# A change to a kernel

A Trainium2 kernel in raw Bass. Each change is traced through the code before it is run; then its result is given, and at the end why.

## The inputs

From the reference program:

~~~python
kernel_name = 'mk_macaron_d1_jaxref_r8_c379bd'
_drawn_inputs = setup_inputs
def setup_inputs(seed: int=0):
    np.random.seed(seed)
    _w = jnp.asarray
    def _L0_attn_setup():
        import jax, jax.numpy as jnp
        import numpy as np
        import math
        DIM = 128
        NUM_HEADS = 16
        HEAD_DIM = DIM // NUM_HEADS
        MAX_BIAS = 8.0
        SCALE = HEAD_DIM ** (-0.5)
        def _alibi_slopes(n):
            def pow2(n):
                start = 2.0 ** (-2.0 ** (-(math.log2(n) - 3)))
                return [start * start ** i for i in range(n)]
            if math.log2(n).is_integer():
                return pow2(n)
            c = 2 ** math.floor(math.log2(n))
            return pow2(c) + _alibi_slopes(2 * c)[0::2][:n - c]
        def _rotate_half(t):
            t1, t2 = jnp.split(t, 2, axis=-1)
            return jnp.concatenate([-t2, t1], axis=-1)
        key = jax.random.key(seed)
        k1, k2, k3, k4 = jax.random.split(key, 4)
        B, N, C = (2, 256, DIM)
        x = jax.random.normal(k1, (B, N, C), dtype=jnp.float32)
        qkv_w = jax.random.normal(k2, (3 * C, C), dtype=jnp.float32) * C ** (-0.5)
        proj_w = jax.random.normal(k3, (C, C), dtype=jnp.float32) * C ** (-0.5)
        proj_b = jax.random.normal(k4, (C,), dtype=jnp.float32) * 0.01
        slopes = jnp.asarray(np.array(_alibi_slopes(NUM_HEADS), dtype=np.float32))
        return {'x': x, 'qkv_w': qkv_w, 'proj_w': proj_w, 'proj_b': proj_b, 'slopes': slopes}
    _L0_attn_in = _L0_attn_setup()
    def _L0_ffn_setup():
        import jax, jax.numpy as jnp
        import numpy as np
        D = 128
        F = 352
        E = 8
        TOP_K = 2
        key = jax.random.key(seed)
        ks = jax.random.split(key, 6)
        std = 0.02
        x = jax.random.normal(ks[0], (2, 256, D), dtype=jnp.float32)
        router_w = jax.random.normal(ks[1], (D, E), dtype=jnp.float32) * std
        w1 = jax.random.normal(ks[2], (E, D, F), dtype=jnp.float32) * std
        v1 = jax.random.normal(ks[3], (E, D, F), dtype=jnp.float32) * std
        w2 = jax.random.normal(ks[4], (E, F, D), dtype=jnp.float32) * std
        bias = jnp.zeros((D,), dtype=jnp.float32)
        return {'x': x, 'router_w': router_w, 'w1': w1, 'v1': v1, 'w2': w2, 'bias': bias}
    _L0_ffn_in = _L0_ffn_setup()
    _d = {'L0_attn_x': _L0_attn_in['x'], 'L0_attn_qkv_w': _L0_attn_in['qkv_w'], 'L0_attn_proj_w': _L0_attn_in['proj_w'], 'L0_attn_proj_b': _L0_attn_in['proj_b'], 'L0_attn_slopes': _L0_attn_in['slopes'], 'L0_ffn_router_w': _L0_ffn_in['router_w'], 'L0_ffn_w1': _L0_ffn_in['w1'], 'L0_ffn_v1': _L0_ffn_in['v1'], 'L0_ffn_w2': _L0_ffn_in['w2'], 'L0_ffn_bias': _L0_ffn_in['bias']}
    _x0 = _d['L0_attn_x']
    _d['L0_attn_x'] = jax.random.normal(jax.random.fold_in(jax.random.key(seed), 1), (8, 256, 128), dtype=_x0.dtype)
    del _x0
    return _d
def setup_inputs(seed=0):
    import zlib
    import numpy as np
    out = dict(_drawn_inputs(seed))
    spreads = {'L0_ffn_bias': (0.0, 0.1)}
    factors = {'L0_attn_proj_b': 5.756,
     'L0_ffn_router_w': 8.0,
     'L0_ffn_w1': 8.0,
     'L0_ffn_v1': 8.0,
     'L0_ffn_w2': 8.0}
    for name, (base, spread) in spreads.items():
        noise = np.random.default_rng([zlib.crc32(name.encode()), seed]).standard_normal(out[name].shape)
        drawn = base * np.exp(spread * noise) if base else spread * noise
        out[name] = jnp.asarray(drawn.astype(out[name].dtype))
    for name, factor in factors.items():
        out[name] = (out[name] * factor).astype(out[name].dtype)
    return out
~~~

## The kernel

This version passes the check below. Parts that the changes do not touch are left out, as marked.

~~~python
from contextlib import ExitStack
import concourse.bass as bass
from concourse import mybir
F32 = mybir.dt.float32
F32R = mybir.dt.float32r
BF16 = mybir.dt.bfloat16
U32 = mybir.dt.uint32
I32 = mybir.dt.int32
ALU = mybir.AluOpType
ACT = mybir.ActivationFunctionType
AX = mybir.AxisListType
B, N, D = 8, 256, 128
P = 128
TB = N // P
NT = B * TB
H, HD = 16, 8
# ... lines 17 to 40 left out
PAIRS = [(0, 0), (1, 0), (2, 0), (0, 1), (1, 1), (0, 2)]
SPREAD = P // HD
FAR = len(PAIRS)
# ... lines 44 to 48 left out
S2_ROWS = P
S1_ROWS = S2_ROWS - 2
VW = 32
RING = 3
CQ, CK, CV, CP, CR, CEND = 0, 128, 256, 384, 512, 520
GROUP_OF = [FIRST_G[p] + i // GS for p in range(3) for i in range(NB[p])]
SLOT = [GS * (FIRST_G[p] + i // GS) % XB + i % GS for p in range(3) for i in range(NB[p])]
LANDED = [16 * SLOT[:n + 1].count(SLOT[n]) for n in range(sum(NB))]
BEFORE = [max((m for m in range(n) if SLOT[m] == SLOT[n]), default=None) for n in range(sum(NB))]
GROUP = [[n for n in range(sum(NB)) if GROUP_OF[n] == g] for g in range(sum(NGS))]
NEXT = {GROUP[g][min(1, len(GROUP[g]) - 1)]: g + 1 for g in range(sum(NGS) - 1) if g + 1 != FIRST_G[1]}
CHUNKS = [(4, 4), (2, 8)]
ROUTED = [CHUNKS[0][1], SPLIT, CHUNKS[1][1]]
S1_SLOTS = [1, 1, 2, 2, 0, 1, 1, 2, 2, 2, 1, 1, 0, 0, 0, 0]
S1_LATE = [0, 0, 0, 1, 1, 1, 2, 2, 2, 2, 2, 2, 1, 0, 0, 0]
def s1_units(b, s):
    slots = S1_LATE if b == 1 else S1_SLOTS
    return range(sum(slots[:s]), sum(slots[:s + 1]))
# ... lines 67 to 73 stand in the diff
    first = [0] * 16 + [0, 1, 2, 4, 5, 6, 8, 9, 10, 12, 13, 14, 16]
    return range(first[n], first[n + 1]) if 16 <= n < 28 else range(0)
def near_parts(n):
    at = [2, 3, 4, 5, 9, 10, 11, 12, 16, 17, 18, 19, 20, 21, 22, 23]
    return [at.index(n)] if n in at else []
def macaron(nc, x, small_w, w1, v1, w2, ffn_bias, proj_b, slopes, ident, dist, dist_t, rope, expert_ids,
            far, ones_rows, out):
    ctx = ExitStack()
    with ctx:
        ctx.enter_context(nc.allow_low_precision(reason="exact splits"))
        def sb(name, shape, dt=F32):
            return ctx.enter_context(nc.sbuf_tensor(name, shape, dt))
# ... lines 86 to 94 left out
        stage = sb("stage", [P, RING * TB * 4 * N])
# ... lines 96 to 99 left out
        probs = stage[:, :].rearrange("p (g k h n) -> p g k h n", g=RING, k=TB, h=4)
# ... lines 101 to 103 left out
        qk_rows = sb("qk_rows", [P, 2 * RING, H, N], BF16)
        qs, ks = [qk_rows[:, i] for i in range(RING)], [qk_rows[:, RING + i] for i in range(RING)]
        qk_f = qk_rows[:, :, :, :].rearrange("p a h n -> p (a h n)").bitcast(F32)
        xn1 = qk_f[:, 6096:6096 + (NT - DT) * 2 * XW].rearrange("p (t k w) -> p t k w", t=NT - DT, k=2)
        xn0 = qk_f[:, 9200:9200 + DT * D].rearrange("p (t d) -> p t d", t=DT)
        zero_rows1 = qk_f[:, 10224:10224 + ZR * XW].rearrange("p (z w) -> p z w", w=XW)
        xT1 = [qk_f[:, 512 * i:512 * i + 512] for i in range(2)]
        vaug = sb("vaug", [P, RING, TB, H, HD + 1])
# ... lines 112 to 117 left out
        lev = sb("lev", [P, 3, 2, N], BF16)
        far_l = lev[0:H, :, 0, :]
# ... lines 120 to 128 left out
        rc = cut(0, 2 * N).rearrange("p (s n) -> p s n", s=2)
        rsn = cut(512, 2 * N).rearrange("p (s n) -> p s n", s=2)
# ... lines 131 to 134 left out
        grow = cut(2304, 2 * TB * D).rearrange("p (k t d) -> p k t d", k=2, t=TB)
        xn2_again = cut(2816, 2 * TB * XW).rearrange("p (s t w) -> p s t w", s=2, t=TB)
        dgel = [cut(2312 + 512 * i, 512) for i in range(2)]
        dhid = [cut(776 + 512 * i, 512) for i in range(3)] + [vaug[:, :, :, :, :].rearrange("p r t h d -> p (r t h d)")[:, 0:512]]
        rc_e = stage[:, 2048:2560].rearrange("p (s n) -> p s n", s=2)
        rsn_e = stage[:, 2560:3072].rearrange("p (s n) -> p s n", s=2)
        xT_e = stage[:, 3072:3328]
        xnat_e = stage[:, 3328:3584].rearrange("p (t d) -> p t d", t=TB)
        late = stage[:, 0:NT * 2 * D].rearrange("p (b k t d) -> p b k t d", b=B, k=2, t=TB)
        dest = sb("dest", [P, sum(NB)], U32)
        oT_l = qk_f[:, 10240:10752]
        xT_l = qk_f[:, 10752:11008]
# ... lines 147 to 152 stand in the diff
        slope_col = sb("slope_col", [H, 1])
        ids = sb("ids", [P, 1, E])
        bst = sb("bst", [P, NT, 6])
        mv = sb("mv", [P, NT, 2])
        rstd = sb("rstd", [P, NT])
        nmr = sb("nmr", [P, NT])
        mhalf = sb("mhalf", [P, 4])
        top = sb("top", [P, NT, 8])
        ix = sb("ix", [P, 4, 8], U32)
        ixf = sb("ixf", [P, 4, 2])
        oh = sb("oh", [P, 2, NT, E], BF16)
        sel = sb("sel", [P, 2, 4, E])
# ... lines 165 to 167 left out
        run.append(qk_f[:, 7168:7168 + 2 * E].rearrange("p (i e) -> p i e", i=2))
# ... lines 169 to 180 left out
        zero_rows2 = qk_f[:, 4096:4096 + (ZG + 1) * XW].rearrange("p (z w) -> p z w", w=XW)
# ... lines 182 to 191 left out
        tables = [Table(qk_f[:, 1024:2048]), Table(scr[:, 0:1024]), Table(qk_f[:, 6144:7168])]
# ... lines 193 to 196 left out
        bank = [ctx.enter_context(nc.psum_tensor(f"bank{i}", [P, 512], F32)) for i in range(8)]
# ... lines 198 to 200 left out
        psS1, psS2, psO, psD, psA = bank[5:7], bank[0:3], bank[3], bank[4], bank[7]
# ... lines 202 to 212 left out
        zero_done = sem("zero_done")
        slope_done, near_step, far_step, far_clean = (sem(n) for n in ("slope_done", "near_step", "far_step", "far_clean"))
        far_out, bias_added, half_done = sem("far_out"), sem("bias_added"), sem("half_done")
        LNS = ("f1", "at", "f2")
# ... lines 217 to 223 left out
        xT_done = [sem(f"xT_done_{w}") for w in LNS]
# ... lines 225 to 238 left out
        v_full_at, v_copied, qk_full, cos_done, sin_done = (sem(n) for n in (
            "v_full_at", "v_copied", "qk_full", "cos_done", "sin_done"))
        split_step = sem("split_step")
        stack_landed = sems("stack_landed", RING)
# ... lines 243 to 266 left out
        def _(sp):
# ... lines 268 to 283 left out
            for k, (f, w) in enumerate(FCH):
# ... lines 285 to 334 left out
                    sp.wait_ge(y_stored[s], stored_count(s, FIRST[p] + NB[p] - 1))
                for b in batches:
                    sp.dma_start(late[:, b], pairs(p, b)).then_inc(late_landed[b], 16)
            def results(batches):
                for b in batches:
                    sp.wait_ge(comb[1], (b + 1) * 4)
                    sp.dma_start(out_v[b], xres[:, b * TB:(b + 1) * TB, :]).then_inc(stored, 16)
            def between_blocks(n):
                if n == 0:
                    sp.wait_ge(wu_lo_done, 1)
                    sp.dma_start(far_v, far).then_inc(far_landed, 16)
                if n == 5:
# ... lines 347 to 355 stand in the diff
                            sp.wait_ge(far_out, 16)
                        far_in(i, n - at)
                if 10 <= n < 15:
                    stack_level(0, (0, 0, 0, 1, 1)[n - 10], (0, 1, 2, 0, 1)[n - 10])
                if n == 15:
                    stack_level(0, 2, 0)
                if 20 <= n < 25:
                    stack_level(1, (0, 0, 0, 1, 1)[n - 20], (0, 1, 2, 0, 1)[n - 20])
                if n == 25:
                    stack_level(1, 2, 0)
            def far_in(i, level):
                for dst, at, kind in ((ks[i], FAR, level), (qs[i], FAR, 6), (qs[i], FAR + 3, 3 + level), (ks[i], FAR + 3, 7)):
                    sp.dma_start(dst[at + level:at + level + SPREAD * (FARS - 1) + 1:SPREAD, :, :],
                                 bass.AP(d_far.tensor, kind * H * FV, [[NEAR, FARS], [FV, H], [1, N]])
                                 ).then_inc(stack_landed[i], 16)
            def pairs(r, b):
                return yp[r][b * 2 * N:(b + 1) * 2 * N, :].rearrange("(k t p) d -> p k t d", k=2, p=P)
            def stack_level(b, level, i):
                if level == 0 and i == 0 and b >= RING:
                    sp.wait_ge(s2_full, 16 * (b - RING + 1))
                if i == 0:
                    sp.wait_ge(split_step, b * 5 + (2, 4, 5)[level])
                for s, dst in ((0, qs[b % RING]), (1, ks[b % RING])):
                    t = [t for t, pair in enumerate(PAIRS) if pair[s] == level][i]
                    sp.dma_start(dst[t::SPREAD, :, :], lev[:, level, s, :]).then_inc(stack_landed[b % RING], 16)
# ... lines 381 to 384 left out
            for b in range(B):
                if b == 0:
                    sp.dma_start(grow, pairs(0, 2)).then_inc(g_landed, 16)
                    for level in range(3):
                        far_in(2, level)
                if b == 0:
                    grow_in(3)
                if b == 1:
                    grow_in(4)
                if b >= 2 and b + 4 < B:
                    grow_in(b + 4)
                if b + 2 < B:
                    for level in range(3):
# ... lines 398 to 404 stand in the diff
            results(range(SPLIT, B))
            sp.wait_ge(stored, B * 16)
        @block.gpsimd
        def _(pool):
            def rstd_of(w, c, first_tile, tiles):
                t = slice(first_tile, first_tile + tiles)
                pool.wait_ge(mean_done[w], (c + 1) * tiles)
                nc.gpsimd.tensor_scalar(rstd[:, t], mv[:, t, 1], EPS, None, ALU.add).then_inc(eps_done[w], 1)
                nc.gpsimd.tensor_scalar(nmr[:, t], mv[:, t, 0], -1.0, None, ALU.mult).then_inc(eps_done[w], 1)
                pool.wait_ge(eps_done[w], 2 * c + 2)
                nc.gpsimd.tensor_tensor(rstd[:, t], rstd[:, t], mhalf[:, 0:tiles], ALU.pow).then_inc(rstd_done[w], 1)
                pool.wait_ge(rstd_done[w], c + 1)
                nc.gpsimd.tensor_tensor(nmr[:, t], nmr[:, t], rstd[:, t], ALU.mult).then_inc(nmr_done[w], 1)
            def scatter(r, c, src, landed, tiles=None, places=(0, 1)):
# ... lines 419 to 422 left out
                for t in tiles or range(c * T, (c + 1) * T):
                    for k in places:
                        nc.gpsimd.indirect_dma_start(
                            out=xs[p][:, :], out_offset=bass.IndirectOffsetOnAxis(ap=pos[:, k, t:t + 1], axis=0),
                            in_=src(t, k), in_offset=None).then_inc(landed, 16)
# ... lines 428 to 430 left out
                nc.gpsimd.indirect_dma_start(
                    out=yp[PHASE[n]][:, :], out_offset=bass.IndirectOffsetOnAxis(ap=dest[:, n:n + 1], axis=0),
                    in_=ysb[:, n % YS, :], in_offset=None).then_inc(y_stored[n % YS], 16)
            def number_pairs(b):
                if b >= 2:
                    pool.wait_ge(scat2[b % 2], 64 * (b // 2))
                for k in range(2):
                    nc.gpsimd.iota(xn2_twice(b, k)[:, :, D].bitcast(U32), [[P, TB]], base=b * 2 * N + k * N, channel_multiplier=1
                                   ).then_inc(numbers_at, 1)
            def copy_again(b):
                pool.wait_ge(xn_done[2], 2 * b + 2)
# ... lines 442 to 448 stand in the diff
                    nc.gpsimd.tensor_tensor(r, r, rs_, ALU.add).then_inc(split_step, 1)
                elif step == 1:
                    pool.wait_ge(split_step, b * 5 + 2)
                    nc.gpsimd.tensor_tensor(r, r, lev[:, 0], ALU.subtract).then_inc(split_step, 1)
                else:
                    pool.wait_ge(split_step, b * 5 + 4)
                    nc.gpsimd.tensor_tensor(lev[:, 2], r, lev[:, 1], ALU.subtract).then_inc(split_step, 1)
            def zero_scatter(p, parts=(0, 1)):
                r, zeros = min(p, 1), zero_rows2 if p else zero_rows1
                pool.wait_ge(zstep[r], 18 if p == 2 else 9)
                pool.wait_ge(numbered, 4 if p else 3)
# ... lines 460 to 500 left out
            for r in range(2):
                nc.gpsimd.iota(run[r][:, 0, :], [[REG, E]], base=0, channel_multiplier=0,
                               allow_small_or_imprecise_dtypes=True).then_inc(pool_const, 1)
            nc.gpsimd.memset(tab_e[:, :, :], 0).then_inc(pool_const, 1)
            nc.gpsimd.memset(tab_r[:, :, :], 0).then_inc(pool_const, 1)
            nc.gpsimd.iota(thr[:, :, :], [[REG, E], [P, 16]], base=0, channel_multiplier=0,
                           allow_small_or_imprecise_dtypes=True).then_inc(pool_const, 1)
            nc.gpsimd.iota(ig[:, :], [[1, GS * max(NGS)]], base=0, channel_multiplier=0,
                           allow_small_or_imprecise_dtypes=True).then_inc(pool_const, 1)
            nc.gpsimd.iota(tri8[:, :, :], [[1, E], [-1, E]], base=0, channel_multiplier=0,
                           allow_small_or_imprecise_dtypes=True).then_inc(pool_const, 1)
# ... lines 512 to 519 stand in the diff
            nc.gpsimd.tensor_scalar(slope8[:, :], slope8[:, :], 8.0, None, ALU.mult).then_inc(slope_done, 1)
            nc.gpsimd.memset(far_rows[:, :, :], 0.0).then_inc(far_clean, 1)
            for i in range(2):
                nc.gpsimd.memset(near[i][:, :, :], 0.0).then_inc(far_clean, 1)
            pool.wait_ge(far_clean, 3)
            nc.gpsimd.memset(idn3[:, :], 0.0).then_inc(far_clean, 1)
            pool.wait_ge(far_clean, 4)
            nc.gpsimd.memset(far_rows[:, 6, FK + NEAR:FV], 1.0).then_inc(far_clean, 1)
            nc.gpsimd.memset(far_rows[:, 7, FK:FK + NEAR], 1.0).then_inc(far_clean, 1)
            pool.wait_ge(far_clean, 6)
            pool.wait_ge(numbered, 3)
            for c in range(1, 4):
                scatter(0, c, lambda t, k: xn1[:, t - DT, k, :], scat1)
            zero_scatter(0)
            for q in range(1, 4):
                add_ffn_bias(0, q)
            pool.wait_ge(scat1, 16 * 2 * (NT - DT))
# ... lines 537 to 544 stand in the diff
            rstd_of(1, 0, 0, TB)
            rstd_of(1, 1, 2, TB)
            for n in range(NB[0]):
                y_scatter(n)
                if n == 0:
                    project_bias(0)
                if n == 6:
                    split_qk(0, 0)
                if n == 9:
                    split_qk(0, 1)
                if n == 11:
# ... lines 556 to 561 stand in the diff
                    split_qk(1, 1)
                if n == 18:
                    split_qk(1, 2)
            rstd_of(1, 2, 4, TB)
            def scatter2(b, tiles=None, places=(0, 1)):
                scatter(1, b, lambda t, k: xn2_twice(t // TB, k)[:, t % TB, :], scat2[b % 2], tiles, places)
            for b in range(B):
                if b + 2 < B:
                    project_bias(b + 2)
                if b >= 2:
# ... lines 572 to 582 stand in the diff
                if b == B - 2:
                    pool.wait_ge(s2_full, 16 * (B - 2))
                    nc.gpsimd.memset(zero_rows2, 0.0).then_inc(zmem, 1)
                    pool.wait_ge(zmem, 7)
                    nc.gpsimd.iota(zero_rows2[:, :, D].bitcast(U32), [[1, ZG + 1]], base=SCRAP, channel_multiplier=ZR
                                   ).then_inc(numbered, 1)
                if b == B - 1:
                    pool.wait_ge(s2_full, 16 * (B - 1))
                    nc.gpsimd.iota(run[2][:, 0, :], [[REG, E]], base=0, channel_multiplier=0,
                                   allow_small_or_imprecise_dtypes=True).then_inc(numbered, 1)
                if b >= 1:
                    copy_again(b - 1)
            scatter2(B - 2)
            for n in range(FIRST[1], sum(NB)):
                y_scatter(n)
                i = n - FIRST[1]
                if i == 0:
                    number_pairs(B - 1)
                    rstd_of(2, B - 1, 2 * B - 2, TB)
# ... lines 602 to 610 left out
        def _(act):
            copy, gelu, exp, ident_f = ACT.Copy, ACT.Gelu, ACT.Exp, ACT.Identity
            act.dma_start(wsm[:, :], small_w).then_inc(small_landed, 16)
            def ln_apply(w, c, first_tile, tiles, dst):
                act.wait_ge(nmr_done[w], c + 1)
                for t in range(first_tile, first_tile + tiles):
                    nc.scalar.activation(dst(t), xres[:, t, :], ident_f, bias=nmr[:, t:t + 1],
                                         scale=rstd[:, t:t + 1]).then_inc(xn_done[w], 1)
            def xT_copy(w, b, dst, src):
                act.wait_ge(xT_full[w], b + 1)
                nc.scalar.activation(dst, src, copy).then_inc(xT_done[w], 1)
            def up_high(e):
                act.wait_ge(up_landed[e], 32)
                nc.scalar.activation(wu[:, e, 0:2 * F], stage_up[:, e, :], copy).then_inc(wu_hi_done, 1)
# ... lines 625 to 627 left out
            def xbT_high(r, g):
# ... lines 629 to 632 left out
                nc.scalar.activation(xbT_hi[g % 2][:, 0:w], psX[r][:, 0:w], copy).then_inc(xbT_hi_done, 1)
            def hT2_copy(r, n):
# ... lines 635 to 637 left out
                nc.scalar.activation(hTs[0:96, n % 2, 2 * P:3 * P], psH[r][n % len(psH[r])][0:96, 2 * P:3 * P], copy
                                     ).then_inc(hT2_done, 1)
            def y_copy(r, n):
# ... lines 641 to 643 left out
                nc.scalar.activation(ysb[:, n % YS, :], psH[r][n % len(psH[r])][:, 3 * P:4 * P], copy).then_inc(y_copied, 1)
# ... lines 645 to 677 left out
            def between_blocks(n):
                for b, ln, lev0 in ((0, 2, 10), (1, 8, 17)):
                    if n == ln:
                        ln_at(b)
                    if n == ln + 1:
                        xT_copy(1, b, xT_e, psA[:, 0:N])
                    if n == ln + 2:
                        values(b)
                    if n == lev0:
                        part(b, 0)
                    if n == lev0 + 2:
                        part(b, 1)
                if n < 3:
                    k = slice(NEAR * n, NEAR * n + NEAR)
                    act.wait_ge(far_clean, 4)
                    nc.scalar.activation(idn3[k, :].rearrange("p (x s) -> p x s", s=P + NEAR)[:, :, 0:NEAR],
                                         idn[k, None, k].broadcast_to([NEAR, P // NEAR, NEAR]), copy).then_inc(idn3_done, 1)
# ... lines 695 to 707 left out
                nc.scalar.activation(dgel[i % 2][0:w], bank[0][0:w, :], gelu).then_inc(dgelu_done, 1)
            def values(b):
                act.wait_ge(v_full_at, b + 1)
                if b >= RING:
                    act.wait_ge(pv_full, 4 * (b - RING + 1))
                if b == 0:
                    act.wait_ge(vaug_done, 1)
                nc.scalar.activation(vaug[:, b % RING, :, :, 0:HD],
                                     psA[:, N:2 * N].rearrange("p (t h d) -> p t h d", t=TB, h=H), copy).then_inc(v_copied, 1)
            def part(b, level):
                act.wait_ge(split_step, b * 5 + 2 * level + 1)
                if level == 0 and b:
# ... lines 720 to 726 stand in the diff
                    act.wait_ge(mrow_landed, 32 * b)
                nc.scalar.activation(ml[:, 0, :], psS1[0][0:H, 0:N], copy).then_inc(ml_hi, 1)
            def max_row(b, level):
                act.wait_ge((ml_hi, ml_done)[level], b + 1)
                act.dma_start(qs[b % RING][S1_ROWS + level:S1_ROWS + level + 1, :, :], ml[:, level, :]).then_inc(mrow_landed, 16)
            def attention_exp(b, j):
                hp, kt, g = j // 2, j % 2, 4 * b + j // 4
                act.wait_ge(s2_full, b * 16 + j + 1)
                if j % 4 == 0 and g >= RING:
                    act.wait_ge(pv_full, g - RING + 1)
                nc.scalar.activation(probs[:, g % RING, kt, 2 * (hp % 2):2 * (hp % 2) + 2, :],
                                     psS2[(b * 16 + j) % 3][:, :].rearrange("p (h n) -> p h n", h=2), exp).then_inc(exp_done, 1)
            def oT_copy(b, half):
# ... lines 740 to 742 left out
                nc.scalar.activation(oT_l if last_of(b) else oT, psO[:, :], copy).then_inc(oT_copied, 1)
            def aT_copy(b):
                act.wait_ge(aT_full, b + 1)
                nc.scalar.activation(xT_l if last_of(b) else xT, psD[:, 0:N], copy).then_inc(aT_done, 1)
# ... lines 747 to 749 left out
            nc.scalar.activation(xd_hi, bank[7][:, :], copy).then_inc(xd_step, 1)
# ... lines 751 to 769 left out
                    xT_of(2)
                if i == 6:
                    ln_of(3)
                if i == 8:
                    xT_of(3)
            blocks(0)
            act.wait_ge(split_step, 10)
            act.wait_ge(near_step, 16)
            gates(0, 4, slice(DT, NT))
            for b in range(B):
                for s in range(16):
                    if s != max_slot(b) or b + 1 == B:
# ... lines 782 to 800 stand in the diff
                        if b >= 1:
                            ln2(b - 1)
                    if s == max_slot(b) and b + 1 < B:
                        max_high(b + 1)
# ... lines 805 to 810 stand in the diff
                        ln_at(b + 3)
            oT_copy(B - 1, 1)
            gates(1, 0, slice(0, SPLIT * TB))
            blocks(1)
            gates(1, 4, slice(SPLIT * TB, NT))
        @block.vector
        def _(dve):
            def ln_stats(w, first_tile, tiles):
                for t in range(first_tile, first_tile + tiles):
                    nc.vector.bn_stats(bst[:, t, :], xres[:, t, :]).then_inc(stats_done[w], 1)
                for t in range(first_tile, first_tile + tiles):
                    dve.wait_ge(stats_done[w], t + 1)
# ... lines 823 to 1082 left out
                    dve.wait_ge(late_landed[b], 16)
                    rows = late[:, b]
                else:
                    dve.wait_ge(g_landed, 16 * (b - 1))
                    rows = grow
                for k in range(2):
                    for t in range(2 * b, 2 * b + 2):
                        if k:
                            dve.wait_ge(comb[r], 4 * (b - at) + t % 2 + 1)
                        nc.vector.scalar_tensor_tensor(xres[:, t, :], rows[:, k, t % 2, :], wts[r][:, t, k:k + 1], xres[:, t, :],
                                                       ALU.mult, ALU.add).then_inc(comb[r], 1)
            def rotate_cos(b):
# ... lines 1095 to 1107 stand in the diff
                dve.wait_ge(s1_full, b * 16 + i + 1)
                if i == 0 and b:
                    dve.wait_ge(mT_full, b)
                nc.vector.tensor_reduce(nm[:, qt, 2 * hp:2 * hp + 2], psS1[i % 2][:, :].rearrange("p (h n) -> p h n", h=2),
                                        AX.X, ALU.max, negate=True).then_inc(max_found, 1)
            def max_low(b):
                dve.wait_ge(ml_hi, b + 1)
                nc.vector.tensor_tensor(ml[:, 1, :], psS1[0][0:H, 0:N], ml[:, 0, :], ALU.subtract).then_inc(ml_done, 1)
            def normalize(b, half):
                dve.wait_ge(o_full, b * 2 + half + 1)
                nc.vector.reciprocal(rden[:, half], psD[:, :].rearrange("p (x v) -> p x v", v=VW)[:, :, HD:HD + 1]
                                     ).then_inc(rden_done, 1)
# ... lines 1120 to 1142 left out
            dve.wait_ge(xT_done[0], 1)
# ... lines 1144 to 1187 left out
            for b in range(B):
                for s in range(16):
                    if s == 2 and b >= 2:
                        route_pos(1, b - 2, rank2)
                    if s == 3 and b == B - 1:
                        zero_rows(1)
                    if 5 <= s < 8 and b == B - 1:
                        block_table(1, s - 5)
                    if s == 8 and b == B - 1:
                        gates(1, 0, 0, slice(0, SPLIT * TB))
                    if s == 9 and b >= 1:
                        attention_add(b - 1)
                        dve.wait_ge(x2_done, b)
                        ln_stats(2, 2 * b - 2, TB)
                    if b + 1 < B:
                        for i in s1_units(b, s):
# ... lines 1204 to 1210 stand in the diff
                    if s == 1 and b == 0:
                        gates(0, 1, 4, slice(DT, NT))
                    if s == 3 and b < 2:
# ... lines 1214 to 1220 stand in the diff
                    if s == max_slot(b) and b + 1 < B:
# ... lines 1222 to 1228 stand in the diff
                            combine(0, b + 4)
                        if s == (15 if b == 1 else 14):
                            combined_stats(b + 4)
                    if s == 15 and b >= 1:
                        route_max(1, b - 1, lg2)
                        route_index(1, b - 1, lg2)
                        route_top(1, b - 1)
            route_pos(1, B - 2, rank2)
            blocks(1)
            gates(1, 1, 4, slice(SPLIT * TB, NT))
            for b in range(SPLIT, B):
                combine(1, b)
        @block.tensor
        def _(pe):
            def logits(r, c, src, lg):
                T = CHUNKS[r][0]
                pe.wait_ge(xT_done[2 * r], c + 1)
                for t in range(T):
                    i = nc.tensor.matmul(lg[:, 8 * t:8 * t + 8], src[:, t * P:(t + 1) * P], wsm[:, CR:CEND], start=True, stop=True)
# ... lines 1248 to 1258 left out
            def dense_T(c):
                if c >= 2:
                    pe.wait_ge(xT_done[0], c)
# ... lines 1262 to 1266 left out
            def dense_up(i):
# ... lines 1268 to 1270 left out
                for col, dst, free, full in ((f, bank[0], dgelu_done, da_full), (F + f, bank[1], dhid_done, dv_full)):
# ... lines 1272 to 1274 left out
                    nc.tensor.matmul(dst[0:w, :], hi, xd_hi, start=True, stop=False)
                    nc.tensor.matmul(dst[0:w, :], hi, xd_lo, start=False, stop=False)
                    nc.tensor.matmul(dst[0:w, :], lo, xd_hi, start=False, stop=True).then_inc(full, 1)
# ... lines 1278 to 1286 left out
            def blocks(r):
# ... lines 1288 to 1290 left out
                def xbT(g):
# ... lines 1292 to 1298 left out
                    for k, n in enumerate(GROUP[g]):
# ... lines 1300 to 1303 left out
                def up(n, dst, a, done):
# ... lines 1305 to 1307 left out
                    nc.tensor.matmul(dst, hi, moving(n, a), start=True, stop=False)
                    nc.tensor.matmul(dst, lo, moving(n, a), start=False, stop=False)
                    nc.tensor.matmul(dst, hi, moving(n, a + 2 * F), start=False, stop=True).then_inc(done, 1)
                def hT(n):
# ... lines 1312 to 1316 left out
                    for k, (f, w) in enumerate(FCH):
                        i = nc.tensor.transpose(ph[n % len(ph)][0:w, k * P:(k + 1) * P], hid[:, n % 2, f:f + w], idn[:, :])
                    i.then_inc(hT_full, 1)
                def down(n):
                    pe.wait_ge(hTs_done, n + 1)
                    pe.wait_ge(hT2_done, n + 1)
                    for k, (f, w) in enumerate(FCH):
# ... lines 1324 to 1366 left out
            def between_blocks(n):
                for b, at in ((0, 3), (1, 9)):
                    if n == at:
                        if b:
                            pe.wait_ge(sin_done, 2 * b)
                        ln_T(1, b, lambda t: xnat_e[:, t, :], psA)
                    if n == at + 1:
                        value_mm(b)
                    if n == at + 2:
                        qk(b)
                for i in s1_early(n):
                    scores_1(0, i)
                if n == 29:
                    max_T(0)
            def ln_T(w, b, src, dst):
                pe.wait_ge(xn_done[w], 2 * b + 2)
                for t in range(TB):
                    i = nc.tensor.transpose(dst[:, t * P:(t + 1) * P], src(t), idn[:, :])
# ... lines 1385 to 1396 stand in the diff
            def scores_1(b, i):
                qt, hp = i // 8, i % 8
                if i == 0:
                    pe.wait_ge(stack_landed[b % RING], ROWS_LANDED + (b // RING + 1) * 16 * 2 * len(PAIRS))
                    if b:
                        pe.wait_ge(ml_done, b)
                if i == 0 and b == 0:
                    pe.wait_ge(near_step, 8)
                    pe.wait_ge(idn3_done, 3)
                if i >= 2:
                    pe.wait_ge(max_found, b * 16 + i - 1)
                o = psS1[i % 2]
                for j in range(2):
                    h = 2 * hp + j
                    nc.tensor.matmul(o[:, j * N:(j + 1) * N], qs[b % RING][0:S1_ROWS, h, qt * P:(qt + 1) * P],
                                     ks[b % RING][0:S1_ROWS, h, :], start=(j == 0), stop=False)
# ... lines 1413 to 1420 left out
            def max_T(b):
                pe.wait_ge(max_found, b * 16 + 16)
                for t in range(TB):
                    i = nc.tensor.transpose(psS1[0][0:H, t * P:(t + 1) * P], nm[:, t, :], idn[:, :])
                i.then_inc(mT_full, 1)
            def scores_2(b, j):
# ... lines 1427 to 1435 left out
                for a in range(2):
                    h = 2 * hp + a
                    nc.tensor.matmul(o[:, a * N:(a + 1) * N], ks[b % RING][0:S2_ROWS, h, kt * P:(kt + 1) * P],
                                     qs[b % RING][0:S2_ROWS, h, :], start=(a == 0), stop=False)
                add_near(o, 1, kt, hp).then_inc(s2_full, 1)
            def weighted_values(b, g):
# ... lines 1442 to 1446 left out
                for kt in range(TB):
                    for j in range(4):
                        m = nc.tensor.matmul(psO[j * VW:j * VW + HD + 1, (g % 2) * N:(g % 2 + 1) * N],
                                             vaug[:, b % RING, kt, 4 * g + j, :], probs[:, (4 * b + g) % RING, kt, j, :],
# ... lines 1451 to 1481 left out
                        dense_T(c)
                    if i == turn + 1:
                        if c >= 2:
                            pe.wait_ge(rt[0], rt_at(0, c - 2, 2 * DT if c == 2 else 2 * DT + 5))
                        logits(0, c, xT1[c % 2], routing_bank(c)[0])
                    if i == rank:
                        ranks(0, c, routing_bank(c)[1])
                if i == 2:
                    pe.wait_ge(down_landed, 48)
                if i >= 2:
                    dense_down(i - 2)
# ... lines 1493 to 1514 stand in the diff
                            pe.wait_ge(rt[1], rt_at(1, b - 1, 0))
                        out_T(b - 1, 1)
                    if s in (5, 9, 13):
                        weighted_values(b, s // 4 - 1)
                    if s == 6 and b >= 1:
                        att_T(b - 1)
                    if s == 8 and b >= 1:
# ... lines 1522 to 1527 stand in the diff
                    if s == 15 and b >= 1:
                        logits(1, b - 1, xT, lg2)
            weighted_values(B - 1, 3)
            ranks(1, B - 2, rank2)
            blocks(1)
def _constants():
    import numpy as np
    ident = np.eye(P, dtype=np.float32)
    pos = np.arange(N)
    dist = np.minimum(pos[None, :P] - pos[:P, None], 0).astype(np.float32)
    inv = (np.float32(1.0) / np.float32(10000.0) ** (np.arange(0, HD, 2, dtype=np.float32) / np.float32(HD))).astype(np.float32)
# ... lines 1539 to 1550 left out
def kernel(L0_attn_x, L0_attn_qkv_w, L0_attn_proj_w, L0_attn_proj_b, L0_attn_slopes, L0_ffn_router_w, L0_ffn_w1,
# ... lines 1552 to 1560 left out
    arrays = {
        "x": L0_attn_x, "small_w": np.concatenate(small, 1), "w1": L0_ffn_w1, "v1": L0_ffn_v1, "w2": L0_ffn_w2,
        "ffn_bias": L0_ffn_bias, "proj_b": L0_attn_proj_b, "slopes": L0_attn_slopes, "ident": ident, "dist": dist,
        "dist_t": dist_t, "rope": rope, "expert_ids": ids, "far": far, "ones_rows": rows,
# ... lines 1565 to 1571 left out
~~~

## The check

Each version is built for the chip and then run in the instruction-level simulator with its race detector on. The run must end, and the outputs must be finite and agree with the reference within bounds. A version can fail by a data race, a semaphore race, a deadlock, NaN or inf, wrong values, a read of memory that it has not written, or a refusal by the build. The simulator fills memory that was never written with NaN and refuses most reads of bytes that still belong to an earlier tile.

## Change 1, to the kernel above

~~~diff
--- before.py
+++ after.py
@@ -67,7 +67,11 @@
 def max_slot(b):
     return 13 if b == 1 else 12
 def shift(b):
-    return 8 if b == 0 else 0
+    return (8, 3)[b] if b < 2 else 0
+def rotate_slot(b):
+    return (9, 7)[b] if b < 2 else 4
+def part_slots(b):
+    return ((11, 13), (9, 11))[b] if b < 2 else (6, 8)
 UP_HIGH = [0, 2, 5, 7, 11, 14, 17]
 UP_LOW = [1, 3, 7, 9, 13, 16, 19]
 def s1_early(n):
@@ -147,6 +151,9 @@
         att_l = qk_f[:, 11008:11264].rearrange("p (t d) -> p t d", t=TB)
         xn2_again_l = qk_f[:, 11264:11264 + 2 * TB * XW].rearrange("p (s t w) -> p s t w", s=2, t=TB)
         gd = stage[:, 5888:5888 + DT * E].rearrange("p (t e) -> p t e", t=DT)
+        rc_1, rsn_1 = sb("rc_1", [P, 2, N]), sb("rsn_1", [P, 2, N])
+        def rotated(b):
+            return ((rc_e, rsn_e), (rc_1[:, :, :], rsn_1[:, :, :]), (rc, rsn))[min(b, 2)]
         hbias, pbias = sb("hbias", [P, D]), sb("pbias", [P, D])
         tri, ones = sb("tri", [P, P], BF16), sb("ones", [P, P], BF16)
         slope8 = sb("slope8", [P, H])
@@ -347,9 +354,12 @@
                     sp.wait_ge(far_step, 10)
                     sp.dma_start(d_far.rearrange("k h n -> h k n"), far_rows[:, :, :]).then_inc(far_out, 16)
                 if n == 6:
-                    sp.wait_ge(zero_done, 2 * RING)
-                    for i in range(RING):
+                    sp.wait_ge(zero_done, 5)
+                    for i in range(2):
                         sp.dma_start(ks[i][S1_ROWS:S2_ROWS, :, :], ones_rows[6:8]).then_inc(stack_landed[i], 16)
+                if n == 19:
+                    sp.wait_ge(zero_done, 6)
+                    sp.dma_start(ks[2][S1_ROWS:S2_ROWS, :, :], ones_rows[6:8]).then_inc(stack_landed[2], 16)
                 for i, at in ((0, 7), (1, 16)):
                     if at <= n < at + 3:
                         if n == 7:
@@ -398,7 +408,8 @@
                         if b == 1 and level == 2:
                             grow_in(5)
                         for i in range(3 - level):
-                            stack_level(b + 2, level, i)
+                            if b or level != 1:
+                                stack_level(b + 2, level, i)
             blocks(1)
             results(range(SPLIT))
             late_rows(2, range(SPLIT, B))
@@ -442,7 +453,7 @@
                 nc.gpsimd.tensor_copy(xn2_twice(b, 1)[:, :, 0:D], xn2_twice(b, 0)[:, :, 0:D]).then_inc(again_done[1], 1)
                 pool.wait_ge(numbers_at, 2 * b + 2)
             def split_qk(b, step):
-                r, rs_ = (rc_e, rsn_e) if b < 2 else (rc, rsn)
+                r, rs_ = rotated(b)
                 if step == 0:
                     pool.wait_ge(cos_done, b + 1)
                     pool.wait_ge(sin_done, b * 2 + 2)
@@ -512,8 +523,11 @@
             nc.gpsimd.memset(mhalf[:, :], -0.5).then_inc(pool_const, 1)
             pool.wait_ge(pool_const, 12)
             nc.gpsimd.tensor_scalar(tri8[:, :, :], tri8[:, :, :], 0.0, None, ALU.is_ge).then_inc(pool_const, 1)
-            for c in range(4):
+            for c in range(3):
                 rstd_of(0, c, 4 * c, 4)
+            nc.gpsimd.memset(qk_f[:, 2048:4096], 0.0).then_inc(zero_done, 1)
+            nc.gpsimd.memset(qk_f[:, 4096:6096], 0.0).then_inc(zero_done, 1)
+            rstd_of(0, 3, 12, 4)
             pool.wait_ge(ids_landed, 32)
             add_ffn_bias(0, 0)
             pool.wait_ge(const_landed, 16 * 3)
@@ -537,8 +551,9 @@
             pool.wait_ge(zero_landed[0], 32)
             pool.wait_ge(spare_landed, 48)
             pool.wait_ge(tab[0], 10)
-            for i in range(2 * RING):
-                nc.gpsimd.memset(qk_f[:, i * 2048:(i + 1) * 2048], 0.0).then_inc(zero_done, 1)
+            nc.gpsimd.memset(qk_f[:, 0:2048], 0.0).then_inc(zero_done, 1)
+            nc.gpsimd.memset(qk_f[:, 6096:8192], 0.0).then_inc(zero_done, 1)
+            nc.gpsimd.memset(qk_f[:, 8192:10240], 0.0).then_inc(zero_done, 1)
             pool.wait_ge(down_done, 3 * E)
             nc.gpsimd.memset(vaug[:, :, :, :, :], 1.0).then_inc(vaug_done, 1)
             pool.wait_ge(rope_landed, 32)
@@ -556,6 +571,8 @@
                     split_qk(0, 2)
                 if n == 8:
                     project_bias(1)
+                if n == 13:
+                    nc.gpsimd.memset(qk_f[:, 10240:12288], 0.0).then_inc(zero_done, 1)
                 if n == 14:
                     split_qk(1, 0)
                 if n == 16:
@@ -572,11 +589,13 @@
                     scatter2(b - 2)
                 if b == B - 1:
                     zero_scatter(1)
-                if b + 3 < B:
+                if b and b + 3 < B:
                     rstd_of(1, b + 3, 2 * b + 6, TB)
                 if b + 2 < B:
                     for step in range(3):
                         split_qk(b + 2, step)
+                if b == 0:
+                    rstd_of(1, 3, 6, TB)
                 if b >= 1:
                     number_pairs(b - 1)
                     rstd_of(2, b - 1, 2 * b - 2, TB)
@@ -720,7 +739,12 @@
                     act.wait_ge(stack_landed[(b - 1) % RING], ROWS_LANDED + ((b - 1) // RING + 1) * 16 * 2 * len(PAIRS))
                 if level == 0 and b == 0:
                     act.wait_ge(far_step, 10)
-                nc.scalar.activation(lev[:, level], rc_e if b < 2 else rc, copy).then_inc(split_step, 1)
+                nc.scalar.activation(lev[:, level], rotated(b)[0], copy).then_inc(split_step, 1)
+            def stack_level(b, level, i):
+                act.wait_ge(split_step, b * 5 + 4)
+                for s, dst in ((0, qs[b % RING]), (1, ks[b % RING])):
+                    t = [t for t, pair in enumerate(PAIRS) if pair[s] == level][i]
+                    act.dma_start(dst[t::SPREAD, :, :], lev[:, level, s, :]).then_inc(stack_landed[b % RING], 16)
             def max_high(b):
                 act.wait_ge(mT_full, b + 1)
                 if b:
@@ -782,19 +806,19 @@
                         attention_exp(b, s)
                     if s == shift(b) and b + 2 < B:
                         xT_copy(1, b + 2, xT, psA[:, 0:N])
-                    if s == 1 + shift(b) and b + 2 < B:
+                    if s == (1 + shift(b) if b else 15) and b + 2 < B:
                         values(b + 2)
                     if s == 2 and b >= 1:
                         oT_copy(b - 1, 1)
                     if s == 7 and b == 0:
                         ln_at(2)
-                    if s == 13 and b == 0:
+                    if s == 1 and b == 1:
                         ln_at(3)
-                    if s == (6 if b else 13) and b + 2 < B:
+                    if s == part_slots(b)[0] and b + 2 < B:
                         part(b + 2, 0)
                     if s == 7 and b >= 1:
                         aT_copy(b - 1)
-                    if s == (8 if b else 15) and b + 2 < B:
+                    if s == part_slots(b)[1] and b and b + 2 < B:
                         part(b + 2, 1)
                     if s == 10:
                         oT_copy(b, 0)
@@ -805,6 +829,11 @@
                         attention_exp(b, s)
                         max_row(b + 1, 0)
                         max_row(b + 1, 1)
+                    if s == part_slots(b)[1] and b == 0:
+                        part(b + 2, 1)
+                    if s == 14 and b == 0:
+                        for i in range(2):
+                            stack_level(b + 2, 1, i)
                     if s == 13 and b >= 1:
                         xT_copy(2, b - 1, xT, psD[:, 0:N])
                     if s == 14 and b >= 1 and b + 3 < B:
@@ -1095,13 +1124,13 @@
                 dve.wait_ge(qk_full, b + 1)
                 if b == 0:
                     dve.wait_ge(rope_landed, 32)
-                else:
+                if b >= 3:
                     dve.wait_ge(split_step, b * 5)
-                nc.vector.tensor_tensor(rc_e if b < 2 else rc, psA[:, :].rearrange("p (s n) -> p s n", s=2),
+                nc.vector.tensor_tensor(rotated(b)[0], psA[:, :].rearrange("p (s n) -> p s n", s=2),
                                         rope_sb[:, 0:1, :].broadcast_to([P, 2, N]), ALU.mult).then_inc(cos_done, 1)
             def rotate_sin(b, half):
                 src, dst = slice(half * 64, half * 64 + 64), slice(64 - half * 64, 128 - half * 64)
-                nc.vector.tensor_tensor((rsn_e if b < 2 else rsn)[dst], psA[src, :].rearrange("p (s n) -> p s n", s=2),
+                nc.vector.tensor_tensor(rotated(b)[1][dst], psA[src, :].rearrange("p (s n) -> p s n", s=2),
                                         rope_sb[src, 1:2, :].broadcast_to([64, 2, N]), ALU.mult).then_inc(sin_done, 1)
             def row_max(b, i):
                 qt, hp = i // 8, i % 8
@@ -1204,7 +1233,7 @@
                             row_max(b + 1, i)
                     if s == 4 and b >= 1:
                         normalize(b - 1, 1)
-                    if s == (4 if b else 11) and b + 2 < B:
+                    if s == rotate_slot(b) and b + 2 < B:
                         rotate_cos(b + 2)
                         rotate_sin(b + 2, 0)
                         rotate_sin(b + 2, 1)
@@ -1214,7 +1243,7 @@
                         combine(0, 2 * b + 2)
                     if s == 4 and b < 2:
                         combined_stats(2 * b + 2)
-                    if s == 9 and b == 0:
+                    if s == 11 and b == 0:
                         combine(0, 3)
                     if s == 11 and b >= 1:
                         normalize(b, 0)
@@ -1222,7 +1251,7 @@
                         max_low(b + 1)
                     if s == 12 and b == 0:
                         normalize(b, 0)
-                    if s == 10 and b == 0:
+                    if s == 13 and b == 0:
                         combined_stats(3)
                     if b >= 1 and b + 4 < B:
                         if s == (14 if b == 1 else 13):
@@ -1385,12 +1414,15 @@
                 i.then_inc(xT_full[w], 1)
             def value_mm(b):
                 pe.wait_ge(xT_done[1], b + 1)
+                if b == 2:
+                    pe.wait_ge(sin_done, 2 * b + 2)
                 for t in range(TB):
                     i = nc.tensor.matmul(psA[:, N + t * P:N + (t + 1) * P], (xT_e if b < 2 else xT)[:, t * P:(t + 1) * P],
                                          wsm[:, CV:CV + P], start=True, stop=True)
                 i.then_inc(v_full_at, 1)
             def qk(b):
-                pe.wait_ge(v_copied, b + 1)
+                pe.wait_ge(xT_done[1], b + 1)
+                pe.wait_ge(v_copied, b if b == 2 else b + 1)
                 for s in range(2):
                     i = nc.tensor.matmul(psA[:, s * N:(s + 1) * N], wsm[:, s * P:(s + 1) * P], xT_e if b < 2 else xT, start=True, stop=True)
                 i.then_inc(qk_full, 1)
@@ -1493,22 +1525,21 @@
             blocks(0)
             for b in range(B):
                 for s in range(16):
-                    if s == max_slot(b) and b + 1 < B:
-                        max_T(b + 1)
                     scores_2(b, s)
                     if b + 1 < B:
                         for i in s1_units(b, s):
                             scores_1(b + 1, i)
                     if s == shift(b) and b + 2 < B:
                         pe.wait_ge(sin_done, 2 * b + 4)
+                        pe.wait_ge(v_copied, b + 2)
                         ln_T(1, b + 2, lambda t: xnat[:, t, :], psA)
                     if s == 1 and b >= 2:
                         ranks(1, b - 2, rank2)
                     if s == 1 and b >= 1:
                         weighted_values(b - 1, 3)
-                    if s == 1 + shift(b) and b + 2 < B:
+                    if s == (1 + shift(b) if b else 14) and b + 2 < B:
                         value_mm(b + 2)
-                    if s == 2 + shift(b) and b + 2 < B:
+                    if s == (2 + shift(b) if b else 9) and b + 2 < B:
                         qk(b + 2)
                     if s == 3 and b >= 1:
                         if b >= 2:
@@ -1522,6 +1553,8 @@
                         project(b - 1)
                     if s == 11:
                         out_T(b, 0)
+                    if s == max_slot(b) and b + 1 < B:
+                        max_T(b + 1)
                     if s == 13 and b >= 1:
                         pe.wait_ge(att_done, 4 * b + 2)
                         ln_T(2, b - 1, lambda t: xn2[:, (b - 1) % 2, t, 0:D], psD)
~~~

### Trace

1. Hunks in order.
 - `shift(1)` becomes 3; `rotate_slot` and `part_slots` are new.
 - New `rc_1`, `rsn_1` (2 KiB per partition each) and `rotated(b)`.
 - SP: ones rows of `ks[0]`, `ks[1]` at n=6 on `zero_done` 5; `ks[2]` at n=19 on 6.
 - SP skips level 1 of batch 2; ACT gains its own `stack_level`.
 - Pool: memsets of `qk_f` split and moved; `rstd_of(1, 3)` moves behind `split_qk(2)`.
 - ACT: `values(2)` at slot 15, `ln_at(3)` at b=1 s=1, parts moved.
 - DVE: `rotate_cos` waits on `split_step` only for b>=3; slots move.
 - PE: `qk(2)` at slot 9 before `value_mm(2)` at 14; `max_T` moves to the slot's later part; new waits on `v_copied`, `sin_done`.

2. Zero counts. Each ring piece is 16*256 bf16, or 2048 fp32. `qs[2]` is 4096:6144, `ks[0]` 6144:8192, `ks[1]` 8192:10240, `ks[2]` 10240:12288. The memsets are 2048:4096, 4096:6096, then 0:2048, 6096:8192, 8192:10240, making `zero_done` 5, and 10240:12288 at n==13, making 6. All 12288 columns are covered once. `zero_done` 5 covers `ks[0]` and `ks[1]`, and the sixth increment is on a later memset of the same engine, Pool, so no other set of increments can meet 5.

3. Does an early memset hit live bytes? `xn1` starts exactly at 6096, `xT1` ends at 1024, `tables[0]` ends at 2048, `xn0`, `zero_rows1` and `run` lie above 6096. `zero_rows2` at 4096 is written only at b == B-2. No printed view lives in 2048:6096 at that time. Views in the lines left out (165 to 191) cannot be judged. The late memset over 10240:12288 covers part of `zero_rows1`, whose reads end at `pool.wait_ge(zero_landed[0], 32)` and `pool.wait_ge(spare_landed, 48)`, earlier on Pool.

4. Ring 2 order. At n==19 SP waits `zero_done` 6 before the ones rows; `far_in(2, level)` and the stack DMAs come later on SP. Can ACT's new DMA into `qs[2]`, `ks[2]` pass the memset? ACT waits `split_step` 14, which needs Pool's `split_qk(2, 1)`, after n==13 in Pool's order; Pool cores may run apart, but ACT got past `split_step` 10, and the DMA itself reaches rows the memset wrote. Pool's step for batch 2 works on all 128 partitions, so each core has finished its memset share before its share of the later step, and the step's increment needs all cores. Closed.

5. Count for ring 2. Level 0 gives 3 indices, level 1 gives 2, level 2 gives 1, each with two DMAs: 12, or 192. SP now issues 8 and ACT 4. `scores_1(2, 0)` waits `ROWS_LANDED` + 192, and `part(3, 0)` the same; both are the full total. The next increments on ring 2 belong to b=5, behind `s2_full` 48. Level 1 indices for s=0 are t=1,4 and for s=1 t=3,4, so `range(2)` fits.

6. `split_step` for batch 2: Pool step 0 makes 11, part 0 makes 12, step 1 makes 13, part 1 makes 14, step 2 makes 15. ACT's DMA waits 14, so `lev[:, 1]` is complete before it is read; it is rewritten only after `part(3, 0)` has seen ring 2 full. SP's level 2 waits 15. Good.

7. Rotation buffers. Batch 1 used to share `rc_e`, guarded by `split_step` 5; now it writes `rc_1` first time, all [P,2,N] by cos and 64+64 partitions by sin, before Pool reads it. Batch 2 writes `rc` with no `split_step` wait. Does something still use those scr bytes? `qk_full` 3 needs `xT_done[1]` 3, from ACT after `act.wait_ge(split_step, 10)`, so the former condition still holds through that chain. `dhid[0]` overlaps `rsn`; PE's dense reads precede `qk(2)` on the in-order PE. Batch 3 rewrites `rc` behind `split_step` 15.

8. psA for batch 2. b=0 s=8: `ln_T` waits `sin_done` 4 and `v_copied` 2. ACT copies to xT. s=9: `qk(2)` waits `xT_done` 3 and `v_copied` 2, then overwrites the bank. DVE rotates at slot 9. s=14: `value_mm(2)` waits `sin_done` 6, so DVE's reads are over; ACT `values(2)` at 15 makes `v_copied` 3. b=1 s=3: `ln_T(1, 3)` waits `sin_done` 6 and `v_copied` 3. The PSUM page of the Trainium skill makes any two engines on one bank × quadrant a collision; each handover here has a wait.

9. psA for batch 3: `ln_T` and `xT_copy` s=3, `value_mm` and `values` s=4, `qk` s=5 on `v_copied` 4, rotation at DVE s=7. `values(3)` needs `pv_full` 4, given by `weighted_values(0, 3)` at b=1 s=1. b=2 s=0: `ln_T` waits `sin_done` 8, `v_copied` 4. `project`'s bank is left out, so its neighbour at s=8 is not judged.

10. xT lifetime. `value_mm(2)` reads xT at slot 14 of b=0, where no `aT_copy` runs. `xT_copy(1, 3)` follows `v_copied` 3. At b=1, `aT_copy(0)` at s=7 waits `aT_full` 1 from PE's `att_T` at s=6, issued after `qk(3)` at s=5; PE matmuls complete in program order, as the TensorE page says. Closed.

11. Cycles in b=0. Pool: `split_qk(2)` waits DVE slot 9, ACT slots 11 and 13; then `rstd_of(1, 3)` waits DVE `combined_stats(3)` at 13, where `combine(0, 3)` was at 11. ACT's `ln_at(3)` waits at b=1 s=1, later than all of these. DVE slot 9 needs PE slot 9, which needs ACT slot 8; scores there need `row_max(1, 12)`, run before the rotation in DVE's slot 9. Norm order c = 2, 3, 4 stays, so `eps_done` counts fit.

12. `max_T` moved. ACT blocks in slot 12 on `mT_full` before its exp. PE in front of `max_T` now has `scores_2(b, 12)`, whose bank of three was last read by exp 9. In b=1 slot 13, `weighted_values(1, 2)` comes first and needs exps 8 to 11. `max_found` 16 per batch: S1_LATE sums to 16 at slot 12, S1_SLOTS at 11. No cycle.

13. b=1 further: `scores_1(2, 0)` at slot 3 needs `split_step` 15, complete without ACT past slot 13 of b=0. `part(3, ·)` at 9 and 11 follow rotation at 7. SP's `grow_in(4)` follows level 2 of batch 2, which no longer depends on later DVE work; DVE's combine(4) at s=3 waits on that. Sp's n==19 wait needs Pool at y block 13, earlier than its own block.

14. Space grows by 4 KiB per partition; the total cannot be formed from the printed lines, so it stays a residual risk, along with hidden views in 2048:6096.

15. No fault follows from printed lines. The riskiest order is `qk(2)` overwriting psA before the values matmul: `qk(2)` itself is closed by its waits on `xT_done` and `v_copied`, the values matmul by `pe.wait_ge(sin_done, 2 * b + 2)` in `value_mm`, and the next `ln_T` by `pe.wait_ge(v_copied, b + 2)` before it. The forecast is a pass.

Verdict before the run: it passes the check (chance of passing: 77 in 100).

### Result

The version deadlocked.

~~~text
DeadlockException: Deadlock detected!
simulate(): machine quiescent with 29 timeline(s) still parked — deadlock:
  core 0 I-1640: parked on SemWait { wait: SyncWait { sync_type: semaphore, id: 233, ant_name: Some("split_step"), wait_mode: sem_ge_imm, wait_value: Some(19), wait_reg: None }, receive_overhead_ns: 35 }
  core 0 I-2756: parked on SemWait { wait: SyncWait { sync_type: semaphore, id: 149, ant_name: Some("nmr_done_f2"), wait_mode: sem_ge_imm, wait_value: Some(1), wait_reg: None }, receive_overhead_ns: 8 }
[cut]
~~~

## Trying a fix

The message, which is cut, shows one wait for `split_step` 19 and one for `nmr_done_f2` 1. The first is 3 * 5 + 4, Pool's wait in `split_qk(3, 2)`; nineteen comes from ACT's `part(3, 1)`. The change moved that part from slot 8 to slot 11 at b=1. ACT first runs `ln2(0)` in slot 10, which likely holds the second wait. That norm count comes from `rstd_of(2, 0, 0, TB)`, which Pool issues at b=1 only behind all steps of `split_qk(3, step)`. So ACT waits for Pool and Pool for a later ACT instruction. The repair can put `part(3, 1)` before `ln2(0)`. Slot 10 does, since its line precedes `if s == 10:`, and keeps the later schedule. For b=0 no `ln2` runs, and (6, 8) is already early enough.

~~~diff
--- before.py
+++ after.py
@@ -72,5 +72,5 @@
     return (9, 7)[b] if b < 2 else 4
 def part_slots(b):
-    return ((11, 13), (9, 11))[b] if b < 2 else (6, 8)
+    return ((11, 13), (9, 10))[b] if b < 2 else (6, 8)
 UP_HIGH = [0, 2, 5, 7, 11, 14, 17]
 UP_LOW = [1, 3, 7, 9, 13, 16, 19]
~~~

ACT now makes `split_step` 19 before it waits in `ln2(0)`. Its own wait for 18 needs only Pool's `split_qk(3, 1)`, which follows `part(3, 0)` in slot 9 and DVE's rotation in slot 7. Pool then reaches 20 and `rstd_of(2, 0, 0, TB)`. No count or space changes. What remains is a race or a second stall in later batches that this stop hid; the moved `max_T` and the left-out lines carry most of that risk. Chance of passing: 80 in 100.

The patched version passed the check.

The run confirms that `part(3, 1)` in slot 10, ahead of `ln2(0)`, ends the deadlock; the patched version was not run on a chip. The body of `ln2` is left out: that it waits for `nmr_done_f2` is read from the message, from its name and from the wait in `ln_apply`. The patch cures the fault. It moves one part one slot earlier and leaves rotation at slot 7 and the rest of the change in place. Moving `rstd_of(2, ...)` ahead of Pool's `split_qk` loop might also break the cycle, but no run tested that.

## Why change 1 failed

The deciding rule comes from the code: an increment issued behind a wait that depends on it never happens. Before the change ACT issued `part(3, 1)` two slots ahead of `ln2(0)`, so Pool could finish `split_qk(3, 2)` and go on to the second norm. The PSUM page of the Trainium skill says the ScalarE and GpSimdE queues are strict FIFO, so a chip would hang too.

The trace in hindsight. Step 11 searched for cycles only in b=0, where `ln2` does not run. Step 13 noted "`part(3, ·)` at 9 and 11 follow rotation at 7", checking that the parts' input was ready and assuming that no earlier ACT wait depended on them. Both engines' orders are printed: `ln2(b - 1)` under `if s == 10:`, and Pool's `split_qk` loop ahead of `rstd_of(2, ...)`.

One smaller slip and one gap. Step 11 names `row_max(1, 12)`, but `scores_1(1, 13)` waits for `max_found` 28, met by `row_max(1, 11)` in slot 8. Step 13 rightly says that `scores_1(2, 0)` needs `split_step` 15, but leaves out that its wait on `stack_landed` also needs ACT's DMAs at slot 14 of b=0. Neither makes a fault, and the patched version passed with both orders unchanged.

To carry over. When a producer moves to a later slot on an in-order engine, list every wait it now stands behind on that engine, in each block the move affects, and check that none depends on the moved increment, directly or through the waits and program order of other engines.
